# A change to a kernel

A Trainium2 kernel in raw Bass. Each change is traced through the code before it is run; then its result is given, and at the end why.

## The inputs

From the reference program:

~~~python
kernel_name = 'mk_flamingo_gated_d1_seqx_r4_439fe1'
~~~

The reference program's inputs, by name, type and shape:

~~~text
x: float32 [8, 256, 512]
ctx_2048: float32 [8, 256, 512]
g_xattn: float32 [1]
g_ffn: float32 [1]
L0_xattn_Wq: float32 [1024, 512]
L0_xattn_Wk: float32 [512, 128]
L0_xattn_Wv: float32 [512, 128]
L0_xattn_Wsk: float32 [512, 128]
L0_xattn_Wsv: float32 [512, 128]
L0_xattn_Wo: float32 [512, 512]
L0_ffn_w_router: float32 [512, 128]
L0_ffn_w_gate: float32 [512, 2048]
L0_ffn_w_up: float32 [512, 2048]
L0_ffn_w_down: float32 [256, 512]
L0_ffn_amplitudes: float32 [128, 8, 2]
L0_ffn_expert_scale: float32 [128]
L0_ffn_shared_w_gate: float32 [512, 512]
L0_ffn_shared_w_up: float32 [512, 512]
L0_ffn_shared_w_down: float32 [512, 512]
~~~

## The kernel

This version passes the check below. Parts that the changes do not touch are left out, as marked.

~~~python
from contextlib import ExitStack
import numpy as np
import concourse.bass as bass
from concourse import mybir
ALU = mybir.AluOpType
ACT = mybir.ActivationFunctionType
AX = mybir.AxisListType
F32 = mybir.dt.float32
F32R = mybir.dt.float32r
P = 128
B, T, HID = 8, 256, 512
H, HK = 32, 8
G = H // HK
D = HID // H
W = 64
NB = T // W
HC = HID // P
TB = T // P
NT = B * TB
UNITS = HK * NB
GROUPS = B * HK
LN_EPS = 1e-5
PASSES = (("hi", "hi"), ("lo", "hi"), ("hi", "lo"))
PARTS = len(PASSES)
DATA, FINE, TOP = W, W + PARTS * D, W + PARTS * D + 2
ROWS = TOP + 2
MASKED = -float(2.0 ** 100)
E, TOPK, KB, FI = 128, 4, 8, 256
FS = 512
FFN_EPS = 1e-8
NG = 4
GT = B * T // NG
TOK = B * T
NS, NE = FS // P, KB * FI // P
SHARED, SDOWN, EXPERT = 1, 1 + NS, 3 + NS
DOWN = EXPERT + NE
HALF = FI // P
TILES = GT // P
# ... lines 39 to 77 stand in the diff
    base = -(-nc.sbuf_base // 64) * 64
    KIB = 1024
    def at(name, where, shape, dt=F32):
        return nc.alloc_sbuf_tensor_at(name, shape, dt, offset=base + where)
    def ps(name, shape):
        return ctx.enter_context(nc.psum_tensor(name, shape, F32))
    def sem(name):
        return ctx.enter_context(nc.semaphore(name))
    WQ = {h: at(f"wq_{h}", n * 16 * KIB, [P, 2 * HC, HID], F32R) for n, h in enumerate(("hi", "lo"))}
    WKV = {h: at(f"wkv_{h}", (32 + n * 8) * KIB, [P, 4, HC, P], F32R) for n, h in enumerate(("hi", "lo"))}
    AT = {h: at(f"actT_{h}", (48 + n * 8) * KIB, [P, 2 * HC, T], F32R) for n, h in enumerate(("hi", "lo"))}
    QS = at("q_stack", 64 * KIB, [P, HK, 2, NB, 2 * W], F32R)
    KS = at("k_stack", 96 * KIB, [P, HK, 2, NB, 2 * W], F32R)
    Q = {h: at(f"qT_{h}", (128 + n * 4) * KIB, [P, 2, NB, 2, W], F32R) for n, h in enumerate(("hi", "lo"))}
# ... lines 92 to 98 stand in the diff
    OT = {h: at(f"oT_{h}", (184 + n * 4) * KIB, [P, TB, HC, P], F32R) for n, h in enumerate(("hi", "lo"))}
    O = at("o_rows", 192 * KIB, [P, TB, HID])
    OS = at("oT_sums", 196 * KIB, [P, T])
    VA = at("v_ones", 197 * KIB, [P, NB, HK, 2 * D])
    X1 = at("x1_rows", 201 * KIB, [P, TB, HID])
    NMT = {h: at(f"max_{h}", (212 + n) * KIB, [HK, 2, P], F32R) for n, h in enumerate(("hi", "lo"))}
    XT = {h: at(f"xnT_{h}", n * 32 * KIB, [P, HC, TOK], F32R) for n, h in enumerate(("hi", "lo"))}
    big = at("big", 64 * KIB, [P, 4, TOK])
    hT = big[:, :, :]
    mixed, cB = big[:, 0:2, :], big[:, 2:4, :]
    SG = at("silu_gate", 96 * KIB, [P, 2, GT])
    logitsT = at("logitsT", 100 * KIB, [P, NG, GT])
    BS = at("basis", 100 * KIB, [P, 2, GT])
    PR_ = at("probs", 108 * KIB, [P, NT, E + 4])
# ... lines 113 to 127 left out
    ident = at("ident", 205 * KIB, [P, P])
    onehot, slopes = at("onehot", 205 * KIB + 512, [P, W]), at("slopes", 205 * KIB + 768, [P, HK, 2, 2])
    key_rows = at("key_rows", 206 * KIB, [P, 2, W])
# ... lines 131 to 137 left out
    gates, tg = little("gates", [P, 2]), little("tanh_gates", [P, 2])
    RI = little("inv_sums", [P, TB, G])
    amp, amp2, mix = little("amp", [P, KB, 2]), little("amp2", [P, KB]), little("mix", [P, KB])
    escale, mix_sum = little("escale", [P, 1]), little("mix_sum", [P, 1])
# ... lines 142 to 147 stand in the diff
    ST = ps("ps_scoresT", [P, 2, 2, 4 * W])
    POB = ps("ps_o", [P, 2, T])
    PNM = ps("ps_o_max", [P, 2, T])
    PO, PN, PM = POB[:, 0, :], PNM[:, 0, :], PNM[0:HK, 1, 0:P]
    PG = SA[:, :, :, :].rearrange("p s h n -> p s (h n)")
    PU = ST[:, :, :, :].rearrange("p s h n -> p s (h n)")
    PC = [POB[:, :, :].rearrange("p h n -> p (h n)"), PNM[:, :, :].rearrange("p h n -> p (h n)")]
    ident_in, consts_in, gates_in = sem("ident_in"), sem("consts_in"), sem("gates_in")
    ctx_in, x_in, x1_in = sem("ctx_in"), sem("x_in"), sem("x1_in")
    stage_in = [sem(f"stage_in{n}") for n in range(8)]
    weights_hi, weights_dve, weights_pool = sem("weights_hi"), sem("weights_dve"), sem("weights_pool")
    ones_set, tg_done, q_rows_set, k_rows_set = sem("ones_set"), sem("tg_done"), sem("q_rows_set"), sem("k_rows_set")
    dve_chain, pool_chain = sem("dve_chain"), sem("pool_chain")
    stats_done, rstd_done, xn_done = sem("stats_done"), sem("rstd_done"), sem("xn_done")
    prep_t, prep_hi = sem("prep_t"), sem("prep_hi")
# ... lines 163 to 169 stand in the diff
    oT_mm, oT_hi, wo_mm, x1_st, x1_ag, x1_rt, x1_n = (
        sem("oT_mm"), sem("oT_hi"), sem("wo_mm"), sem("x1_st"), sem("x1_ag"), sem("x1_rt"), sem("x1_n"))
    xT_mm, xT_hi, x1_kept, xT_kept = sem("xT_mm"), sem("xT_hi"), sem("x1_kept"), sem("xT_kept")
    xT_in = [sem(f"xT_in{q}") for q in range(NG - 1)]
# ... lines 174 to 184 left out
    x_t = a["x"].rearrange("b (t p) d -> p b t d", p=P)
# ... lines 186 to 193 left out
    halves = [kv_half(0), kv_half(1)]
# ... lines 195 to 199 left out
    FIRST_Q, FIRST_V, FIRST_O = 2, 2 + 2 * HC, 4 + 2 * HC
    BY_DVE = FIRST_V
# ... lines 202 to 205 left out
    def wait_split(eng, n):
        if n < BY_DVE:
            eng.wait_ge(weights_dve, n + 1)
        else:
            eng.wait_ge(weights_pool, n - BY_DVE + 1)
# ... lines 211 to 213 left out
    def passed(*job):
        return JOBS[job] + 1
    def tile_columns(i):
        src, t = i // TB, i % TB
# ... lines 218 to 227 left out
    def cols(w, n):
        return w.rearrange("(c p) n -> p c n", p=P)[:, :, n * P:(n + 1) * P]
# ... lines 230 to 245 left out
        return DL[h][:, s].rearrange("p (c j) n -> p c (j n)", c=HALF)
    def down_bank(t):
        return PJ[:, t % 2, :] if t // 2 % 2 == 0 else PC[t % 2]
# ... lines 249 to 258 stand in the diff
            dst = stage[:, n % 8, :]
# ... lines 260 to 298 stand in the diff
                sp.dma_start(QS[TOP + j:TOP + j + 1, n % HK].rearrange("p a i n -> p (a i) n").bitcast(F32),
                             NMT[h][:, n % 2, :].bitcast(F32)).then_inc(max_in[n % HK], 16)
        def load(idx, first, second):
            if idx >= 2:
                sp.wait_ge(w_lo, (idx - 1) * 2)
            for dst, src in zip(raw_places(idx), (first, second)):
# ... lines 305 to 355 stand in the diff
        load_shared(3)
        def spread_row(k):
            if k < 2:
# ... lines 359 to 385 left out
    def _(pool):
# ... lines 387 to 399 left out
        def x_roots(b):
            pool.wait_ge(stats_done, TB * (b + 1))
            inverse_roots(mv, ve, rstd, tmp, b).then_inc(rstd_done, 1)
        def x1_roots(b):
            pool.wait_ge(x1_ag, TB * (b + 1))
            inverse_roots(x1_mv, x1_ve, x1_rstd, x1_tmp, b).then_inc(x1_rt, 1)
        def weights_low(n):
            pool.wait_ge(weights_hi, n + 1)
            pool.tensor_tensor(halves[n][1]["lo"], staged(n), halves[n][1]["hi"].bitcast(F32),
                               ALU.subtract).then_inc(weights_pool, 1)
        def split_lo(idx):
            pool.wait_ge(w_hi, idx * 2 + 2)
            for src, hi, lo in zip(raw_places(idx), split_places("hi", idx), split_places("lo", idx)):
                pool.tensor_tensor(lo, src, hi.bitcast(F32), ALU.subtract).then_inc(w_lo, 1)
# ... lines 414 to 446 stand in the diff
            for t in range(NG):
                pool.wait_ge(basis_done, e * NG + t + 1)
                if e == 2 or e == 3:
                    pool.wait_ge(basis_done, (e - HALF) * NG + t + 1)
                dst = mixed[:, e % HALF, group_columns(t)]
# ... lines 452 to 458 left out
    def _(act):
        def weights_high(n):
            act.wait_ge(stage_in[n % 8], 16 * (n // 8) + 16)
            act.activation(halves[n][1]["hi"], staged(n), ACT.Copy).then_inc(weights_hi, 1)
        def key_rows_out(g):
            act.activation(KS[:, g].rearrange("p v j (s w) -> p v (j s) w", s=2),
                           key_rows[:].unsqueeze(2).broadcast_to([P, 2, NB * 2, W]), ACT.Copy).then_inc(k_rows_set, 1)
        def prep_high(b, i):
            act.wait_ge(prep_t, 4 * b + i + 1)
# ... lines 468 to 480 stand in the diff
        def max_high(n):
            act.wait_ge(nm_t, n + 1)
            act.activation(NMT["hi"][:, n % 2, :], PM, ACT.Copy).then_inc(nm_hi, 1)
        def exponentials(n):
            g, j = n // NB, n % NB
            act.wait_ge(st_mm, n + 1)
            if j == 0 and g >= 2:
                act.wait_ge(pv_mm, g - 1)
# ... lines 489 to 492 left out
        def pv_out(n):
            act.wait_ge(pv_mm, n + 1)
            if n >= 1:
                act.wait_ge(o_turned, n)
            act.activation(OS[:], PO, ACT.Copy).then_inc(oT_out, 1)
# ... lines 498 to 502 left out
        def x_high(b, t):
            act.wait_ge(xT_mm, TB * b + t + 1)
            act.activation(xT_place("hi", b, t), chunks(PJ[:, bank("x", b, t), :]), ACT.Copy).then_inc(xT_hi, 1)
        def split_hi(idx, used=None):
# ... lines 507 to 511 left out
        def logits_high(q):
            act.wait_ge(router_mm, q + 1)
            act.activation(logitsT[:, q, :], PG[:, q % 2 if q < 3 else 0, :], ACT.Copy).then_inc(logits_out, 1)
        def silu(q):
            act.wait_ge(gate_mm, q + 1)
# ... lines 517 to 536 stand in the diff
        act.activation(tg[:], gates[:], ACT.Tanh).then_inc(tg_done, 1)
# ... lines 538 to 577 stand in the diff
            if q == 7:
                split_hi(SHARED + 2, (up_mm, used[0, 3] + 1))
            if q == 8:
                split_hi(SHARED + 3, (up_mm, used[1, 3] + 1))
# ... lines 582 to 594 left out
            act.activation(DL["hi"][:, t % 2], at_tile(hT, t), ACT.Copy).then_inc(sd_hi, 1)
# ... lines 596 to 630 left out
    def _(dve):
# ... lines 632 to 647 left out
        def weights_low(n):
            dve.wait_ge(weights_hi, n + 1)
            dve.tensor_tensor(halves[n][1]["lo"], staged(n), halves[n][1]["hi"].bitcast(F32),
                              ALU.subtract).then_inc(weights_dve, 1)
        def prep_low(b, i):
            dve.wait_ge(prep_hi, 4 * b + i + 1)
            dve.tensor_tensor(AT["lo"][tile_columns(i)], chunks(PJ[:, bank("prep", b, i), :]),
# ... lines 655 to 663 stand in the diff
            dve.tensor_tensor(Q["lo"][:, r // 2, :, r % 2, :],
                              PJ[:, bank("q", b, r), 0:T].rearrange("p (i w) -> p i w", i=NB),
                              Q["hi"][:, r // 2, :, r % 2, :].bitcast(F32), ALU.subtract).then_inc(pj_done, 1)
        def v_out(b):
            dve.wait_ge(v_mm, b + 1)
            dve.tensor_copy(VT[:, b % 2].rearrange("p j s w -> p s j w"),
                            PJ[:, bank("v", b, 0), :].rearrange("p (s j w) -> p s j w", s=2, j=NB)).then_inc(pj_done, 1)
# ... lines 671 to 674 left out
            dve.tensor_copy(VA[:, :, :, 0:D], PJ[:, bank("turn_v", b, 0), :].rearrange(
                "p (j g d) -> p j g d", j=NB, g=HK)).then_inc(pj_done, 1)
        def maxima(n):
# ... lines 678 to 681 left out
            keys = 4 * W if i else 2 * W
            dve.tensor_reduce(NM[:, g % 2].rearrange("p (a i) -> p a i", a=2)[:, :, i], SA[:, n % 2, :, 0:keys],
                              AX.X, ALU.max, negate=True).then_inc(max_done, 1)
        def max_low(n):
            dve.wait_ge(nm_hi, n + 1)
            dve.tensor_tensor(NMT["lo"][:, n % 2, :], PM, NMT["hi"][:, n % 2, :].bitcast(F32),
                              ALU.subtract).then_inc(nm_lo, 1)
        def norm(n):
            b, g = divmod(n, HK)
            dve.wait_ge(o_turned, n + 1)
            v = PN.rearrange("p (t r e) -> p t r e", t=TB, r=G)
            dve.reciprocal(RI[:], v[:, :, :, D]).then_inc(inv_done, 1)
# ... lines 694 to 699 left out
        def rows_low(b, t):
            dve.wait_ge(oT_hi, TB * b + t + 1)
            dve.tensor_tensor(OT["lo"][:, t], chunks(PJ[:, bank("rows", b, t), :]),
                              OT["hi"][:, t].bitcast(F32), ALU.subtract).then_inc(pj_done, 1)
# ... lines 704 to 709 left out
            dve.scalar_tensor_tensor(out=X1[:, t, :], in0=PJ[:, bank("wo", b, t), :], scalar=tg[:, 0:1],
                                     in1=X1[:, t, :], op0=ALU.mult, op1=ALU.add).then_inc(pj_done, 1)
# ... lines 712 to 721 left out
        def x_low(b, t):
            dve.wait_ge(xT_hi, TB * b + t + 1)
            dve.tensor_tensor(xT_place("lo", b, t), chunks(PJ[:, bank("x", b, t), :]),
                              xT_place("hi", b, t).bitcast(F32), ALU.subtract).then_inc(pj_done, 1)
        def times(q, dst):
            dve.wait_ge(silu_done, q + 1)
            dve.wait_ge(up_mm, q + 1)
            return dve.tensor_tensor(dst, PU[:, q % 2, :], SG[:, q % 2, :], ALU.mult).then_inc(prod_done, 1)
        def shared_times(q):
            n, t = TILES_S[q]
# ... lines 732 to 790 stand in the diff
            link(dve.tensor_tensor(amp[:], amp[:], amp[:], ALU.mult))
            link(dve.tensor_tensor(amp2[:], amp[:, :, 0], amp[:, :, 1], ALU.add))
# ... lines 793 to 844 left out
            dve.tensor_tensor(DL["lo"][:, t % 2], at_tile(hT, t), DL["hi"][:, t % 2].bitcast(F32),
                              ALU.subtract).then_inc(sd_lo, 1)
# ... lines 847 to 870 left out
            dve.tensor_tensor(pair_part("lo", p % 2), pair_rows(p), pair_part("hi", p % 2).bitcast(F32),
                              ALU.subtract).then_inc(d_lo, 1)
# ... lines 873 to 885 left out
    def _(pe):
        def product(out, stat, mov, cs, before=None):
# ... lines 888 to 921 left out
        def queries(b, r):
            dst = take_bank("q", b, r)
            product(dst[:, 0:T], lambda h, c: WQ[h][:, c, r * P:(r + 1) * P], lambda h, c: AT[h][:, c, :], range(2 * HC),
                    (lambda c: wait_split(pe, FIRST_Q + c)) if b == 0 and r == 0 else None).then_inc(q_mm, 1)
        def turn_v(b):
            dst = take_bank("turn_v", b, 0)
            pe.wait_ge(pj_done, passed("v", b, 0))
            for j in range(NB):
                ins = pe.transpose(dst[:, j * P:(j + 1) * P], VT[:, b % 2, j].rearrange("p s w -> p (s w)"), ident[:])
            ins.then_inc(v_turned, 1)
        def scores(n):
# ... lines 933 to 940 stand in the diff
            keys = KS[0:TOP, g].rearrange("p v j n -> p (v j) n")[:, i:i + 3 * blocks - 2:3, :]
            for c in range(2):
                ins = pe.matmul(SA[:, n % 2, c, 0:blocks * 2 * W], QS[0:TOP, g, c, i, :], keys, start=True, stop=True)
            ins.then_inc(s_mm, 1)
        def turn_max(n):
# ... lines 946 to 953 stand in the diff
            g, j = divmod(u, NB)
            if j == 0:
                pe.wait_ge(max_in[g], 32 * (b + 1))
# ... lines 957 to 962 left out
        def times_v(n):
# ... lines 964 to 968 left out
            for j in range(NB):
                cols_j = min(2 * W, T - j * W)
                for r in range(G):
                    ins = pe.matmul(PO[32 * r:32 * r + 2 * D, j * W:j * W + cols_j], VA[:, j, g, :],
                                    PT[:, n % 2, 2 * j:2 * j + cols_j // W, r, :],
                                    start=j == 0, stop=j == NB - 1, skip_group_check=True)
            ins.then_inc(pv_mm, 1)
        def turn_o(n):
# ... lines 977 to 983 stand in the diff
        def turn_rows(b, t):
            dst = take_bank("rows", b, t)
            pe.wait_ge(o_done, HK * (b + 1))
# ... lines 987 to 989 left out
        def times_wo(b, t):
            dst = take_bank("wo", b, t)
            pe.wait_ge(pj_done, passed("rows", b, t))
            product(dst, lambda h, c: OT[h][:, t, c, :], lambda h, c: WO[h][:, c, :], range(HC)).then_inc(wo_mm, 1)
# ... lines 994 to 1028 left out
        def shared_gate_up(q):
            n, t = TILES_S[q]
            pe.wait_ge(w_lo, 2 * (SHARED + n) + 2)
            gate_up(q, (SHARED + n) % 2, t)
# ... lines 1033 to 1035 left out
        for src in range(2):
            ins = keys_values("k", 0, src, 0)
        ins.then_inc(k_mm, 1)
        for r in range(G):
            queries(0, r)
# ... lines 1041 to 1089 stand in the diff
                pe.wait_ge(pj_done, len(JOBS))
            if q >= 2:
                pe.wait_ge(logits_in, q - 1)
# ... lines 1093 to 1156 left out
    onehot, per_head = np.zeros((P, W), np.float32), np.zeros((P, H), np.float32)
# ... lines 1158 to 1185 left out
~~~

## The check

Each version is built for the chip and then run in the instruction-level simulator with its race detector on. The run must end, and the outputs must be finite and agree with the reference within bounds. A version can fail by a data race, a semaphore race, a deadlock, NaN or inf, wrong values, a read of memory that it has not written, or a refusal by the build. The simulator fills memory that was never written with NaN and refuses most reads of bytes that still belong to an earlier tile.

## Change 1, to the kernel above

~~~diff
--- before.py
+++ after.py
@@ -39,39 +39,40 @@
 PAIRS = NT // 2
 LAST = NE - 1
 SPILLED = B - 2
-LAG = 12
-NM_TURN, PV, PV_OUT, TURN_O, NORM = 6, LAG + 5, LAG + 6, LAG + 8, LAG + 9
-PREP, V_PROJ, K_PROJ, TURN_V = (0, 2, 4, 6), (8, 9), (10, 11), 14
-Q_PROJ, TURN_ROWS, TIMES_WO, TURN_X = (16, 20, 22, 25), (18, 19), (21, 23), (28, 29)
-STATS, NORMALISE = (12, 13), (15, 16)
-X1_ROOTS, X1_NORMALISE = 25, 27
-STACK_K = tuple(4 * g + LAG + 4 for g in range(HK))
-STACK_Q = tuple(max(4 * g + LAG + 4, 27 + g // 2) for g in range(HK))
+LAG = 14
+NM_TURN, PV, PV_OUT, TURN_O, NORM = 5, LAG + 5, LAG + 6, LAG + 9, LAG + 10
+TURNS_BETWEEN = (TURN_O - NM_TURN) // NB
+LOAD_ROWS, STATS, NORMALISE = -59, (-48, -47), (-38, -37)
+PREP, K_PROJ, Q_PROJ, V_PROJ = (-32, -31, -30, -29), (-27, -26), (-24, -22, -20, -18), (-4, -3)
+KEEP_K, KEEP_Q = K_PROJ[1] + 2, Q_PROJ[3] + 2
+TURN_V, TURN_ROWS, TIMES_WO, TURN_X = 16, (53, 54), (56, 58), (63, 64)
+LOAD_X1, X1_ROOTS, X1_NORMALISE, KEEP_X = 42, 59, (62, 63), 67
+PAIRED = HK // 2
+STACK_K = tuple(4 * g + LAG + 4 - UNITS for g in range(HK))
+STACK_Q = tuple(8 * p + LAG + 8 - UNITS for p in range(PAIRED))
 END = B * UNITS
-SLOTS = END + UNITS
+SLOTS = END + UNITS + 6
+def due(n, offset, first=0):
+    b, rest = divmod(n - offset, UNITS)
+    return b if rest == 0 and first <= b < B else None
+def group_due(n, offset):
+    g, rest = divmod(n - offset, NB)
+    return g if rest == 0 and 0 <= g < GROUPS else None
 TILES_S = [(n, t) for n in (0, 1) for t in range(3)] + [(0, 3), (1, 3)] + [(n, t) for n in (2, 3) for t in range(4)]
-ROUTER_AT = {0: 0, 2: 1, 4: 2, 30: 3}
-SHARED_AT = {13: 0, 15: 1, 19: 2, 22: 3, 25: 4, 27: 5}
+ROUTER_AT = {0: 0, 3: 1, 6: 2, 34: 3}
+SHARED_AT = {15: 0, 17: 1, 20: 2, 23: 3, 25: 4, 28: 5}
 FIRST_TILES = len(SHARED_AT)
 def projections():
     order = [("prep", 0, i) for i in range(4)] + [("k", 0, 0)] + [("q", 0, r) for r in range(G)] + [("v", 0, 0)]
+    order += [("prep", 1, i) for i in range(4)] + [("k", 1, 0)]
+    kinds = [("prep", PREP, 2), ("k", K_PROJ[1:], 2), ("q", Q_PROJ, 1), ("v", V_PROJ[1:], 1), ("turn_v", (TURN_V,), 0),
+             ("rows", TURN_ROWS, 0), ("wo", TIMES_WO, 0), ("x", TURN_X, 0)]
     for n in range(SLOTS):
-        b, s = divmod(n, UNITS)
-        if b + 1 < B:
-            if s in PREP:
-                order.append(("prep", b + 1, PREP.index(s)))
-            if s == V_PROJ[1]:
-                order.append(("v", b + 1, 0))
-            if s == K_PROJ[1]:
-                order.append(("k", b + 1, 0))
-            if s in Q_PROJ:
-                order.append(("q", b + 1, Q_PROJ.index(s)))
-        if b < B and s == TURN_V:
-            order.append(("turn_v", b, 0))
-        if b >= 1:
-            for name, at in (("rows", TURN_ROWS), ("wo", TIMES_WO), ("x", TURN_X)):
-                if s in at:
-                    order.append((name, b - 1, at.index(s)))
+        for kind, offsets, first in kinds:
+            for i, offset in enumerate(offsets):
+                b = due(n, offset, first)
+                if b is not None:
+                    order.append((kind, b, i))
     return {job: n for n, job in enumerate(order)}
 def build(nc, a, out):
     ctx = ExitStack()
@@ -92,7 +93,7 @@
     VT = at("vT", 136 * KIB, [P, 2, NB, 2, W])
     CTX = at("ctx_rows", 140 * KIB, [P, TB, HID])
     XN = at("xn_rows", 144 * KIB, [P, TB, HID])
-    K = {"hi": at("kT_hi", 148 * KIB, [P, 2, NB, 2, W], F32R), "lo": at("kT_lo", 208 * KIB, [P, 2, NB, 2, W], F32R)}
+    K = {h: at(f"kT_{h}", (148 + n * 2) * KIB, [P, NB, 2, W], F32R) for n, h in enumerate(("hi", "lo"))}
     WO = {h: at(f"wo_{h}", (152 + n * 8) * KIB, [P, HC, HID], F32R) for n, h in enumerate(("hi", "lo"))}
     PT = at("probsT", 168 * KIB, [P, 2, 2 * NB, G, W])
     stage = at("w_stage", 168 * KIB, [P, 8, HID])
@@ -142,6 +143,8 @@
     per_tile = {n: little(n, [P, NT]) for n in ("row_max", "row_sum", "row_inv", "top_sum", "top_inv")}
     x1_kept_d = nc.dram_tensor("x1_kept", (B, T, HID), F32).ap().rearrange("b (t p) d -> p b t d", p=P)
     xT_kept_d = nc.dram_tensor("xT_kept", (SPILLED, 2, P, HC, T), F32).ap()
+    q_kept_d = nc.dram_tensor("q_kept", (2, HK, PARTS, D, 2 * NB * 2 * W), F32).ap()
+    k_kept_d = nc.dram_tensor("k_kept", (2, HK, PARTS, D, NB * 2 * W), F32).ap()
     c_rows = nc.dram_tensor("coeff_rows", (KB, TOK), F32).ap()
     PJ = ps("ps_proj", [P, 2, HID])
     SA = ps("ps_scores", [P, 2, 2, 4 * W])
@@ -163,7 +166,9 @@
     q_mm, k_mm, v_mm, q_hi, k_hi = sem("q_mm"), sem("k_mm"), sem("v_mm"), sem("q_hi"), sem("k_hi")
     pj_done = sem("pj_done")
     v_turned = sem("v_turned")
-    k_in, q_in, max_in = ([sem(f"{n}_in{g}") for g in range(HK)] for n in ("k", "q", "max"))
+    k_kept, q_kept = sem("k_kept"), sem("q_kept")
+    k_in, max_in = ([sem(f"{n}_in{g}") for g in range(HK)] for n in ("k", "max"))
+    q_in = [sem(f"q_in{p}") for p in range(PAIRED)]
     s_mm, max_done, nm_t, nm_hi, nm_lo = sem("s_mm"), sem("max_done"), sem("nm_t"), sem("nm_hi"), sem("nm_lo")
     st_mm, exp_done, pv_mm, oT_out, o_turned, inv_done, o_done = (
         sem("st_mm"), sem("exp_done"), sem("pv_mm"), sem("oT_out"), sem("o_turned"), sem("inv_done"), sem("o_done"))
@@ -249,10 +254,10 @@
     block = ctx.enter_context(nc.Block())
     @block.sync
     def _(sp):
+        sp.dma_start(XN[:], x_t[:, 0]).then_inc(x_in, 16)
+        sp.dma_start(ident[:], a["identity"]).then_inc(ident_in, 16)
         sp.dma_start(CTX[:], ctx_t[:, 0]).then_inc(ctx_in, 16)
-        sp.dma_start(ident[:], a["identity"]).then_inc(ident_in, 16)
-        sp.dma_start(XN[:], x_t[:, 0]).then_inc(x_in, 16)
-        for n in range(len(halves)):
+        def weight(n):
             if n >= 8:
                 wait_split(sp, n - 8)
             src = halves[n][0]
@@ -260,39 +265,38 @@
             if len(src.shape) == 3:
                 dst = chunks(dst)
             sp.dma_start(dst, src).then_inc(stage_in[n % 8], 16)
-            if n == 1:
-                for dst, src in ((onehot[:], a["onehot"]), (slopes[:], a["slopes"]), (key_rows[:], a["key_rows"])):
-                    sp.dma_start(dst, src).then_inc(consts_in, 16)
-            if n == 9:
-                for dst, src in ((gates[:, 0:1], a["g_xattn"].partition_broadcast(P)),
-                                 (gates[:, 1:2], a["g_ffn"].partition_broadcast(P)),
-                                 (amp[:], a["L0_ffn_amplitudes"]),
-                                 (escale[:], a["L0_ffn_expert_scale"].rearrange("(e o) -> e o", o=1))):
-                    sp.dma_start(dst, src).then_inc(gates_in, 16)
         def load_rows(b):
             sp.wait_ge(prep_t, 4 * b)
+            sp.dma_start(XN[:], x_t[:, b]).then_inc(x_in, 16)
             sp.dma_start(CTX[:], ctx_t[:, b]).then_inc(ctx_in, 16)
-            sp.dma_start(XN[:], x_t[:, b]).then_inc(x_in, 16)
+        def keep_k(b):
+            sp.wait_ge(pj_done, passed("k", b, 0))
+            for j, (_, part) in enumerate(PASSES):
+                sp.dma_start(k_kept_d[b % 2, :, j], K[part][:].rearrange("p j s w -> p (j s w)").bitcast(F32)
+                             ).then_inc(k_kept, 16)
+        def keep_q(b):
+            sp.wait_ge(pj_done, passed("q", b, G - 1))
+            for j, (part, _) in enumerate(PASSES):
+                sp.dma_start(q_kept_d[b % 2, :, j], Q[part][:].rearrange("p a i r w -> p (a i r w)").bitcast(F32)
+                             ).then_inc(q_kept, 16)
         def stack_k(b, g):
-            sp.wait_ge(pj_done, passed("k", b, 0))
+            sp.wait_ge(k_kept, 16 * PARTS * (b + 1))
             if b == 0:
                 sp.wait_ge(k_rows_set, g + 1)
             else:
                 sp.wait_ge(st_mm, (b - 1) * UNITS + NB * (g + 1))
-            for j, (_, part) in enumerate(PASSES):
-                src = K[part][g * D:(g + 1) * D, b % 2].rearrange("p j s w -> p (j s w)")
-                sp.dma_start(KS[DATA + j * D:DATA + (j + 1) * D, g].rearrange("p v j n -> p v (j n)").bitcast(F32),
-                             src.unsqueeze(1).broadcast_to([D, 2, NB * 2 * W]).bitcast(F32)).then_inc(k_in[g], 16)
-        def stack_q(b, g):
-            sp.wait_ge(pj_done, passed("q", b, G - 1))
+            rows = k_kept_d[b % 2, g].rearrange("j d n -> (j d) n")
+            sp.dma_start(KS[DATA:FINE, g].rearrange("p v j n -> p v (j n)").bitcast(F32),
+                         rows.unsqueeze(1).broadcast_to([PARTS * D, 2, NB * 2 * W])).then_inc(k_in[g], 16)
+        def stack_q(b, p):
+            gs = slice(2 * p, 2 * p + 2)
+            sp.wait_ge(q_kept, 16 * PARTS * (b + 1))
             if b == 0:
-                sp.wait_ge(q_rows_set, 2 * (g + 1))
+                sp.wait_ge(q_rows_set, 4 * (p + 1))
             else:
-                sp.wait_ge(st_mm, (b - 1) * UNITS + NB * (g + 1))
-            for j, (part, _) in enumerate(PASSES):
-                sp.dma_start(QS[DATA + j * D:DATA + (j + 1) * D, g].rearrange("p a i n -> p (a i n)").bitcast(F32),
-                             Q[part][g * D:(g + 1) * D].rearrange("p a i r w -> p (a i r w)").bitcast(F32)
-                             ).then_inc(q_in[g], 16)
+                sp.wait_ge(st_mm, (b - 1) * UNITS + 2 * NB * (p + 1))
+            sp.dma_start(QS[DATA:FINE, gs].rearrange("p g a i n -> p g (a i n)").bitcast(F32),
+                         q_kept_d[b % 2, gs].rearrange("g j d n -> (j d) g n")).then_inc(q_in[p], 16)
         def stack_max(n):
             sp.wait_ge(nm_lo, n + 1)
             for j, h in enumerate(("hi", "lo")):
@@ -305,51 +309,79 @@
                 sp.dma_start(dst.rearrange("p (c n) -> p c n", c=src.shape[1]), src).then_inc(raw_in[idx % 2], 16)
         def load_shared(n):
             load(SHARED + n, cols(a["L0_ffn_shared_w_gate"], n), cols(a["L0_ffn_shared_w_up"], n))
+        for n in range(FIRST_O):
+            weight(n)
+            if n == 1:
+                for dst, src in ((onehot[:], a["onehot"]), (slopes[:], a["slopes"]), (key_rows[:], a["key_rows"])):
+                    sp.dma_start(dst, src).then_inc(consts_in, 16)
         load_rows(1)
+        keep_k(0)
+        for n in range(FIRST_O, len(halves)):
+            weight(n)
         for g in range(HK):
             stack_k(0, g)
-            stack_q(0, g)
+        keep_q(0)
+        for p in range(PAIRED):
+            stack_q(0, p)
+        keep_k(1)
+        for dst, src in ((gates[:, 0:1], a["g_xattn"].partition_broadcast(P)),
+                         (gates[:, 1:2], a["g_ffn"].partition_broadcast(P)),
+                         (amp[:], a["L0_ffn_amplitudes"]),
+                         (escale[:], a["L0_ffn_expert_scale"].rearrange("(e o) -> e o", o=1))):
+            sp.dma_start(dst, src).then_inc(gates_in, 16)
         for n in range(SLOTS):
-            b, s = divmod(n, UNITS)
-            if n >= NM_TURN + 1 and (n - NM_TURN - 1) % NB == 0 and (n - NM_TURN - 1) // NB < GROUPS:
-                stack_max((n - NM_TURN - 1) // NB)
-            for at_slot, stack in ((STACK_K, stack_k), (STACK_Q, stack_q)):
-                for g in range(HK):
-                    if n >= at_slot[g] and (n - at_slot[g]) % UNITS == 0 and (n - at_slot[g]) // UNITS + 1 < B:
-                        stack((n - at_slot[g]) // UNITS + 1, g)
-            if s == PREP[3] + 2 and b + 2 < B:
-                load_rows(b + 2)
-            if b >= 1:
-                if s == 8:
-                    if b >= 2:
-                        sp.wait_ge(xT_mm, TB * (b - 1))
-                    sp.dma_start(X1[:], x_t[:, b - 1]).then_inc(x1_in, 16)
-                for t in range(TB):
-                    if s == TIMES_WO[t] + 2:
-                        sp.wait_ge(pj_done, passed("wo", b - 1, t))
-                        sp.dma_start(x1_kept_d[:, b - 1, t], X1[:, t, :]).then_inc(x1_kept, 16)
-            if b >= 2 and s == 0 and b - 2 < SPILLED:
-                sp.wait_ge(pj_done, passed("x", b - 2, TB - 1))
+            m = group_due(n, NM_TURN + 1)
+            if m is not None:
+                stack_max(m)
+            b = due(n, KEEP_K, 2)
+            if b is not None:
+                keep_k(b)
+            b = due(n, KEEP_Q, 1)
+            if b is not None:
+                keep_q(b)
+            for g in range(HK):
+                b = due(n, STACK_K[g], 1)
+                if b is not None:
+                    stack_k(b, g)
+            for p in range(PAIRED):
+                b = due(n, STACK_Q[p], 1)
+                if b is not None:
+                    stack_q(b, p)
+            b = due(n, LOAD_ROWS, 2)
+            if b is not None:
+                load_rows(b)
+            b = due(n, LOAD_X1)
+            if b is not None:
+                if b >= 1:
+                    sp.wait_ge(xT_mm, TB * b)
+                sp.dma_start(X1[:], x_t[:, b]).then_inc(x1_in, 16)
+            for t in range(TB):
+                b = due(n, TIMES_WO[t] + 2)
+                if b is not None:
+                    sp.wait_ge(pj_done, passed("wo", b, t))
+                    sp.dma_start(x1_kept_d[:, b, t], X1[:, t, :]).then_inc(x1_kept, 16)
+            b = due(n, KEEP_X)
+            if b is not None and b < SPILLED:
+                sp.wait_ge(pj_done, passed("x", b, TB - 1))
                 for j, h in enumerate(("hi", "lo")):
-                    sp.dma_start(xT_kept_d[b - 2, j].rearrange("p c n -> p (c n)"),
+                    sp.dma_start(xT_kept_d[b, j].rearrange("p c n -> p (c n)"),
                                  OT[h][:, :, :, :].rearrange("p t c n -> p (t c n)").bitcast(F32)).then_inc(xT_kept, 16)
-            if b == B - 1:
-                if s == 13:
-                    for g in range(HK):
-                        sp.wait_ge(q_in[g], 48 * B)
-                    router = cols(a["L0_ffn_w_router"], 0)
-                    load(0, router[:, 0:2], router[:, 2:4])
-                    load_shared(0)
-                if s >= 14 and s < 14 + SPILLED:
-                    m = s - 14
-                    sp.wait_ge(pj_done, passed("q", B - 1, G - 1))
-                    sp.wait_ge(xT_kept, 32 * (m + 1))
-                    for j, h in enumerate(("hi", "lo")):
-                        sp.dma_start(XT[h][:, :, m * T:(m + 1) * T].bitcast(F32), xT_kept_d[m, j]).then_inc(xT_in[m // 2], 16)
-                if s == 24:
-                    load_shared(1)
-                if s == 28:
-                    load_shared(2)
+            s = n - (END - UNITS)
+            if s == 1:
+                sp.wait_ge(q_kept, 16 * PARTS * B)
+                router = cols(a["L0_ffn_w_router"], 0)
+                load(0, router[:, 0:2], router[:, 2:4])
+                load_shared(0)
+            if 14 <= s < 14 + SPILLED:
+                m = s - 14
+                sp.wait_ge(pj_done, passed("v", B - 1, 0))
+                sp.wait_ge(xT_kept, 32 * (m + 1))
+                for j, h in enumerate(("hi", "lo")):
+                    sp.dma_start(XT[h][:, :, m * T:(m + 1) * T].bitcast(F32), xT_kept_d[m, j]).then_inc(xT_in[m // 2], 16)
+            if s == 24:
+                load_shared(1)
+            if s == 28:
+                load_shared(2)
         sp.wait_ge(xT_mm, NT)
         sp.wait_ge(x1_kept, 16 * NT)
         sp.dma_start(X[:, :, :].rearrange("p (b t) d -> p b t d", t=TB), x1_kept_d).then_inc(all_in, 16)
@@ -414,33 +446,37 @@
         link(pool.memset(half[:], -0.5))
         x_roots(0)
         pool.wait_ge(consts_in, 48)
-        for g in range(HK):
+        def query_rows(g):
             for c in range(2):
                 pool.tensor_tensor(QS[:, g, c].rearrange("p i (r w) -> p i r w", r=2),
                                    onehot[:].unsqueeze(1).unsqueeze(1).broadcast_to([P, NB, 2, W]),
                                    slopes[:, g, c].unsqueeze(1).unsqueeze(3).broadcast_to([P, NB, 2, W]),
                                    ALU.mult).then_inc(q_rows_set, 1)
-            if g == 3:
-                weights_low(FIRST_V)
-                weights_low(FIRST_V + 1)
+        for g in range(4):
+            query_rows(g)
+        weights_low(FIRST_V)
+        weights_low(FIRST_V + 1)
+        x_roots(1)
+        for g in range(4, HK):
+            query_rows(g)
         pool.memset(VA[:], 1.0).then_inc(ones_set, 1)
         for n in range(FIRST_O, len(halves)):
             weights_low(n)
-        x_roots(1)
         for n in range(SLOTS):
-            b, s = divmod(n, UNITS)
-            if s == STATS[1] + 1 and b + 2 < B:
-                x_roots(b + 2)
-            if b >= 1 and s == X1_ROOTS:
-                x1_roots(b - 1)
-            if b == B - 1:
-                if s == 19:
-                    split_lo(0)
-                if s == 21:
-                    split_lo(SHARED)
-                if s == 31:
-                    split_lo(SHARED + 1)
-            if b == B and s == LAG:
+            b = due(n, STATS[1] + 1, 2)
+            if b is not None:
+                x_roots(b)
+            b = due(n, X1_ROOTS)
+            if b is not None:
+                x1_roots(b)
+            s = n - (END - UNITS)
+            if s == 19:
+                split_lo(0)
+            if s == 21:
+                split_lo(SHARED)
+            if s == 31:
+                split_lo(SHARED + 1)
+            if n == END + LAG:
                 pool.wait_ge(st_mm, END)
                 pool.memset(PR_[:, :, E:E + 4], -5.0).then_inc(pads_set, 1)
         def add_up(e):
@@ -468,13 +504,14 @@
             act.activation(AT["hi"][tile_columns(i)], chunks(PJ[:, bank("prep", b, i), :]), ACT.Copy).then_inc(prep_hi, 1)
         def k_high(b):
             act.wait_ge(k_mm, b + 1)
-            act.activation(K["hi"][:, b % 2].rearrange("p j s w -> p s j w"),
+            if b >= 1:
+                act.wait_ge(k_kept, 16 * PARTS * b)
+            act.activation(K["hi"][:].rearrange("p j s w -> p s j w"),
                            PJ[:, bank("k", b, 0), :].rearrange("p (s j w) -> p s j w", s=2, j=NB),
                            ACT.Copy).then_inc(k_hi, 1)
         def q_high(b, r):
             if b >= 1 and r == 0:
-                for g in range(HK):
-                    act.wait_ge(q_in[g], 48 * b)
+                act.wait_ge(q_kept, 16 * PARTS * b)
             act.wait_ge(q_mm, G * b + r + 1)
             act.activation(Q["hi"][:, r // 2, :, r % 2, :],
                            PJ[:, bank("q", b, r), 0:T].rearrange("p (i w) -> p i w", i=NB), ACT.Copy).then_inc(q_hi, 1)
@@ -517,20 +554,28 @@
             if q >= 2:
                 act.wait_ge(prod_done, q - 1)
             act.activation(SG[:, q % 2, :], PG[:, q % 2, :], ACT.Silu).then_inc(silu_done, 1)
-        for n in range(2):
+        prep_high(0, 0)
+        prep_high(0, 1)
+        for n in range(3):
             weights_high(n)
+        prep_high(0, 2)
+        prep_high(0, 3)
+        for n in range(3, 7):
+            weights_high(n)
+        k_high(0)
+        for n in range(7, FIRST_V):
+            weights_high(n)
+        act.wait_ge(consts_in, 48)
+        for r in range(G):
+            key_rows_out(2 * r)
+            key_rows_out(2 * r + 1)
+            q_high(0, r)
+            if r == 1:
+                weights_high(FIRST_V)
+                weights_high(FIRST_V + 1)
         for i in range(4):
-            prep_high(0, i)
-        for n in range(2, FIRST_V):
-            weights_high(n)
-            if n == 2:
-                act.wait_ge(consts_in, 48)
-            key_rows_out(n - 2)
-        k_high(0)
-        weights_high(FIRST_V)
-        weights_high(FIRST_V + 1)
-        for r in range(G):
-            q_high(0, r)
+            prep_high(1, i)
+        k_high(1)
         for n in range(FIRST_O, len(halves)):
             weights_high(n)
         act.wait_ge(gates_in, 64)
@@ -538,40 +583,44 @@
         for n in range(BY_DVE, len(halves)):
             wait_split(act, n)
         for n in range(SLOTS):
-            b, s = divmod(n, UNITS)
-            if 0 <= s - 1 and b + 1 < B:
-                if s - 1 in PREP:
-                    prep_high(b + 1, PREP.index(s - 1))
-                if s - 1 == K_PROJ[1]:
-                    k_high(b + 1)
-                if s - 1 in Q_PROJ:
-                    q_high(b + 1, Q_PROJ.index(s - 1))
-            if b >= 1:
-                for t in range(TB):
-                    if s - 1 == TURN_ROWS[t]:
-                        rows_high(b - 1, t)
-                    if s - 1 == TURN_X[t]:
-                        x_high(b - 1, t)
+            for i in range(4):
+                b = due(n, PREP[i] + 1, 2)
+                if b is not None:
+                    prep_high(b, i)
+            b = due(n, K_PROJ[1] + 1, 2)
+            if b is not None:
+                k_high(b)
+            for i in range(G):
+                b = due(n, Q_PROJ[i] + 1, 1)
+                if b is not None:
+                    q_high(b, i)
+            for t in range(TB):
+                b = due(n, TURN_ROWS[t] + 1)
+                if b is not None:
+                    rows_high(b, t)
+                b = due(n, TURN_X[t] + 1)
+                if b is not None:
+                    x_high(b, t)
             if LAG <= n < END + LAG:
                 exponentials(n - LAG)
-            if n >= NM_TURN and (n - NM_TURN) % NB == 0 and (n - NM_TURN) // NB < GROUPS:
-                max_high((n - NM_TURN) // NB)
-            if n >= PV_OUT and (n - PV_OUT) % NB == 0 and (n - PV_OUT) // NB < GROUPS:
-                pv_out((n - PV_OUT) // NB)
-            if b == B - 1:
-                if s == 18:
-                    split_hi(0)
-                if s == 20:
-                    for g in range(HK):
-                        act.wait_ge(k_in[g], 48 * B)
-                    split_hi(SHARED)
-                if s == 30:
-                    split_hi(SHARED + 1)
-            if b == B:
-                if s - 1 in ROUTER_AT:
-                    logits_high(ROUTER_AT[s - 1])
-                if s - 1 in SHARED_AT:
-                    silu(SHARED_AT[s - 1])
+            m = group_due(n, NM_TURN)
+            if m is not None:
+                max_high(m)
+            m = group_due(n, PV_OUT)
+            if m is not None:
+                pv_out(m)
+            s = n - (END - UNITS)
+            if s == 18:
+                split_hi(0)
+            if s == 20:
+                act.wait_ge(k_kept, 16 * PARTS * B)
+                split_hi(SHARED)
+            if s == 30:
+                split_hi(SHARED + 1)
+            if n - 1 - END in ROUTER_AT:
+                logits_high(ROUTER_AT[n - 1 - END])
+            if n - 1 - END in SHARED_AT:
+                silu(SHARED_AT[n - 1 - END])
         used = {(n, t): q for q, (n, t) in enumerate(TILES_S)}
         for q in range(FIRST_TILES, len(TILES_S)):
             silu(q)
@@ -655,9 +704,9 @@
                               AT["hi"][tile_columns(i)].bitcast(F32), ALU.subtract).then_inc(pj_done, 1)
         def k_low(b):
             dve.wait_ge(k_hi, b + 1)
-            dve.tensor_tensor(K["lo"][:, b % 2].rearrange("p j s w -> p s j w"),
+            dve.tensor_tensor(K["lo"][:].rearrange("p j s w -> p s j w"),
                               PJ[:, bank("k", b, 0), :].rearrange("p (s j w) -> p s j w", s=2, j=NB),
-                              K["hi"][:, b % 2].bitcast(F32).rearrange("p j s w -> p s j w"), ALU.subtract
+                              K["hi"][:].bitcast(F32).rearrange("p j s w -> p s j w"), ALU.subtract
                               ).then_inc(pj_done, 1)
         def q_low(b, r):
             dve.wait_ge(q_hi, G * b + r + 1)
@@ -732,59 +781,79 @@
             times(q, hT[:, n, group_columns(t)])
         row_stats(0, 0)
         row_stats(0, 1)
+        prep_low(0, 0)
+        prep_low(0, 1)
+        weights_low(0)
         normalise(0, 0)
         normalise(0, 1)
-        weights_low(0)
         weights_low(1)
-        for i in range(4):
-            prep_low(0, i)
-        for n in range(2, BY_DVE):
+        weights_low(2)
+        prep_low(0, 2)
+        prep_low(0, 3)
+        for n in range(3, 7):
             weights_low(n)
         k_low(0)
+        for n in range(7, BY_DVE):
+            weights_low(n)
         for r in range(G):
             q_low(0, r)
+            if r == 1:
+                row_stats(1, 0)
+                row_stats(1, 1)
         v_out(0)
-        row_stats(1, 0)
-        row_stats(1, 1)
         normalise(1, 0)
         normalise(1, 1)
+        for i in range(4):
+            prep_low(1, i)
+        k_low(1)
         for n in range(SLOTS):
-            b, s = divmod(n, UNITS)
             if n < END:
                 maxima(n)
-            if b + 1 < B:
-                if s - 1 in PREP:
-                    prep_low(b + 1, PREP.index(s - 1))
-                if s - 1 == V_PROJ[1]:
-                    v_out(b + 1)
-                if s - 1 == K_PROJ[1]:
-                    k_low(b + 1)
-                if s - 1 in Q_PROJ:
-                    q_low(b + 1, Q_PROJ.index(s - 1))
-            if b < B and s - 1 == TURN_V:
+            for i in range(4):
+                b = due(n, PREP[i] + 1, 2)
+                if b is not None:
+                    prep_low(b, i)
+            b = due(n, K_PROJ[1] + 1, 2)
+            if b is not None:
+                k_low(b)
+            for i in range(G):
+                b = due(n, Q_PROJ[i] + 1, 1)
+                if b is not None:
+                    q_low(b, i)
+            b = due(n, V_PROJ[1] + 1, 1)
+            if b is not None:
+                v_out(b)
+            b = due(n, TURN_V + 1)
+            if b is not None:
                 v_turned_out(b)
-            if b >= 1:
-                for t in range(TB):
-                    if s - 1 == TURN_ROWS[t]:
-                        rows_low(b - 1, t)
-                    if s - 1 == TIMES_WO[t]:
-                        residual(b - 1, t)
-                    if s == X1_NORMALISE + t - 0:
-                        x1_normalise(b - 1, t)
-                    if s - 1 == TURN_X[t]:
-                        x_low(b - 1, t)
-            if n >= NM_TURN and (n - NM_TURN) % NB == 0 and (n - NM_TURN) // NB < GROUPS:
-                max_low((n - NM_TURN) // NB)
-            if n >= NORM and (n - NORM) % NB == 0 and (n - NORM) // NB < GROUPS:
-                norm((n - NORM) // NB)
-            if b + 2 < B:
-                for t in range(TB):
-                    if s == STATS[t]:
-                        row_stats(b + 2, t)
-                    if s == NORMALISE[t]:
-                        normalise(b + 2, t)
-            if b == B and s - 1 in SHARED_AT:
-                shared_times(SHARED_AT[s - 1])
+            for t in range(TB):
+                b = due(n, TURN_ROWS[t] + 1)
+                if b is not None:
+                    rows_low(b, t)
+                b = due(n, TIMES_WO[t] + 1)
+                if b is not None:
+                    residual(b, t)
+                b = due(n, TURN_X[t] + 1)
+                if b is not None:
+                    x_low(b, t)
+                b = due(n, X1_NORMALISE[t])
+                if b is not None:
+                    x1_normalise(b, t)
+            m = group_due(n, NM_TURN)
+            if m is not None:
+                max_low(m)
+            m = group_due(n, NORM)
+            if m is not None:
+                norm(m)
+            for t in range(TB):
+                b = due(n, STATS[t], 2)
+                if b is not None:
+                    row_stats(b, t)
+                b = due(n, NORMALISE[t], 2)
+                if b is not None:
+                    normalise(b, t)
+            if n - 1 - END in SHARED_AT:
+                shared_times(SHARED_AT[n - 1 - END])
         probs = PR_[:, :, 0:E]
         def mixture():
             dve.wait_ge(gates_in, 64)
@@ -933,8 +1002,8 @@
             b, u = divmod(n, UNITS)
             g, i = divmod(u, NB)
             if i == 0:
-                pe.wait_ge(k_in[g], 48 * (b + 1))
-                pe.wait_ge(q_in[g], 48 * (b + 1))
+                pe.wait_ge(k_in[g], 16 * (b + 1))
+                pe.wait_ge(q_in[g // 2], 16 * (b + 1))
             if n >= 2:
                 pe.wait_ge(max_done, n - 1)
             blocks = 2 if i else 1
@@ -946,8 +1015,8 @@
             pe.wait_ge(max_done, NB * (n + 1))
             if n >= 1:
                 pe.wait_ge(nm_lo, n)
-            if n >= 4:
-                pe.wait_ge(o_done, n - 3)
+            if n > TURNS_BETWEEN:
+                pe.wait_ge(o_done, n - TURNS_BETWEEN)
             pe.transpose(PM, NM[:, n % 2, :], ident[:]).then_inc(nm_t, 1)
         def scores_turned(n):
             b, u = divmod(n, UNITS)
@@ -977,7 +1046,7 @@
             pe.wait_ge(oT_out, n + 1)
             if n >= 1:
                 pe.wait_ge(o_done, n)
-            pe.wait_ge(nm_lo, min(n + 4, GROUPS))
+            pe.wait_ge(nm_lo, min(n + TURNS_BETWEEN + 1, GROUPS))
             for t in range(TB):
                 ins = pe.transpose(PN[:, t * P:(t + 1) * P], OS[:, t * P:(t + 1) * P], ident[:])
             ins.then_inc(o_turned, 1)
@@ -1041,49 +1110,67 @@
         for src in range(2):
             ins = keys_values("v", 0, src, FIRST_V)
         ins.then_inc(v_mm, 1)
+        for i in range(4):
+            prep(1, i)
+        for src in range(2):
+            ins = keys_values("k", 1, src, 0)
+        ins.then_inc(k_mm, 1)
         for n in range(SLOTS):
-            b, s = divmod(n, UNITS)
             if n < END:
                 scores(n)
             if LAG <= n < END + LAG:
                 scores_turned(n - LAG)
-            if n >= NM_TURN and (n - NM_TURN) % NB == 0 and (n - NM_TURN) // NB < GROUPS:
-                turn_max((n - NM_TURN) // NB)
-            if n >= PV and (n - PV) % NB == 0 and (n - PV) // NB < GROUPS:
-                times_v((n - PV) // NB)
-            if n >= TURN_O and (n - TURN_O) % NB == 0 and (n - TURN_O) // NB < GROUPS:
-                turn_o((n - TURN_O) // NB)
-            if b + 1 < B:
-                if s in PREP:
-                    prep(b + 1, PREP.index(s))
-                if s in V_PROJ:
-                    ins = keys_values("v", b + 1, V_PROJ.index(s), FIRST_V)
-                    if s == V_PROJ[1]:
+            m = group_due(n, NM_TURN)
+            if m is not None:
+                turn_max(m)
+            m = group_due(n, PV)
+            if m is not None:
+                times_v(m)
+            m = group_due(n, TURN_O)
+            if m is not None:
+                turn_o(m)
+            for i in range(4):
+                b = due(n, PREP[i], 2)
+                if b is not None:
+                    prep(b, i)
+            for src in range(2):
+                b = due(n, K_PROJ[src], 2)
+                if b is not None:
+                    ins = keys_values("k", b, src, 0)
+                    if src == 1:
+                        ins.then_inc(k_mm, 1)
+            for i in range(G):
+                b = due(n, Q_PROJ[i], 1)
+                if b is not None:
+                    queries(b, i)
+            for src in range(2):
+                b = due(n, V_PROJ[src], 1)
+                if b is not None:
+                    ins = keys_values("v", b, src, FIRST_V)
+                    if src == 1:
                         ins.then_inc(v_mm, 1)
-                if s in K_PROJ:
-                    ins = keys_values("k", b + 1, K_PROJ.index(s), 0)
-                    if s == K_PROJ[1]:
-                        ins.then_inc(k_mm, 1)
-                if s in Q_PROJ:
-                    queries(b + 1, Q_PROJ.index(s))
-            if b < B and s == TURN_V:
+            b = due(n, TURN_V)
+            if b is not None:
                 turn_v(b)
-            if b >= 1:
-                for t in range(TB):
-                    if s == TURN_ROWS[t]:
-                        turn_rows(b - 1, t)
-                    if s == TIMES_WO[t]:
-                        if b == 1 and t == 0:
-                            for m in range(FIRST_O, len(halves)):
-                                wait_split(pe, m)
-                        times_wo(b - 1, t)
-                    if s == TURN_X[t]:
-                        turn_x(b - 1, t)
-            if b == B:
-                if s in ROUTER_AT:
-                    router(ROUTER_AT[s])
-                if s in SHARED_AT:
-                    shared_gate_up(SHARED_AT[s])
+            for t in range(TB):
+                b = due(n, TURN_ROWS[t])
+                if b is not None:
+                    turn_rows(b, t)
+            for t in range(TB):
+                b = due(n, TIMES_WO[t])
+                if b is not None:
+                    if b == 0 and t == 0:
+                        for m in range(FIRST_O, len(halves)):
+                            wait_split(pe, m)
+                    times_wo(b, t)
+            for t in range(TB):
+                b = due(n, TURN_X[t])
+                if b is not None:
+                    turn_x(b, t)
+            if n - END in ROUTER_AT:
+                router(ROUTER_AT[n - END])
+            if n - END in SHARED_AT:
+                shared_gate_up(SHARED_AT[n - END])
         def turn_logits(q):
             pe.wait_ge(logits_out, q + 1)
             if q == 0:
~~~

### Trace

1. Hunks in order.
- Constants: LAG 14, NM_TURN 5, TURN_O 23, NORM 24, negative offsets, `due`, `group_due`, a new JOBS order.
- K becomes one batch deep: hi at 148 KiB, lo at 150 KiB.
- DRAM `q_kept_d` and `k_kept_d`, semaphores `k_kept` and `q_kept`, and `q_in` per pair.
- SP: new prologue, `keep_k`, `keep_q`, stacks read from DRAM, new slot dispatch.
- Pool, ACT, DVE, PE: prologue reordered and slots dispatched by `due`.
- PE waits: k_in and q_in 16*(b+1), and TURNS_BETWEEN in `turn_max` and `turn_o` (bank PNM).

2. Sizes and slots. HK=8, NB=4, D=16, UNITS=32, END=256, SLOTS=294. K takes 4*2*64*4 = 2048 bytes per half, so the pair fills 148 to 152 KiB and stops where WO begins. The last `TURN_X` falls at 7*32+64 = 288, inside 294. TURN_X[1] and PREP[0] share a slot modulo 32; PE, ACT and DVE all take prep first, as `kinds` does. The job numbers agree.

3. Does single-buffered K get overwritten early? `k_high(b)` has `act.wait_ge(k_kept, 16 * PARTS * b)`, which is 48 for b=1 and equals the three DMAs of `keep_k(0)`. `keep_k(b)` waits for `passed("k", b, 0)`, which follows `k_low(b)`. Only one batch of increments can be in flight, so the full count is unambiguous. Q has the same form. Closed by that wait.

4. DRAM reuse with `b % 2`. `keep_k(2)` waits for pj_done from k(2), projected at PE slot 38. PE passed scores(28) before that, whose `k_in[7]` wait covers the last `stack_k(0, g)` read. Q(2) runs from slot 40, after every pair's q_in wait. The reads are over before the second writes.

5. Operand shapes. The `keep_k` source is [128,512] and its destination [8,16,512]: equal counts, with partition g*16+d mapping to (g,d). The earlier `stack_max` also pairs [1,8,128] with [8,128]. `stack_q` moves [48,2,1024] on both sides. `stack_k` broadcasts [48,2,512] on its source, which may repeat.

6. QS and KS overwrites. stack_k(1,0) at slot 18 waits st_mm 4; unit 3 is turned at slot 17. stack_q(1,0) at slot 22 waits st_mm 8; unit 7 is turned at slot 21. Scores of batch 1 start at 32. These are neither early nor deadlocked.

7. Prologue. SP's weight(8..11) need splits 0..3. DVE reaches weights_low(3) after prep_low(0,3), and no wait there needs a later SP item except x rows and identity, which are issued first. load_rows(1) needs prep_t 4. row_stats(1) follows q_low(0,1) and needs only load_rows(1). PE's prep(1) follows v(0), so `prep_high(1, i)` cannot overwrite AT under v(0)'s reads. `prep` and `tile_columns` are partly left out; which source is tile 0 is not settled by printed lines.

8. Bank PNM holds both PN and PM. turn_max(m) runs at slot 4m+5 and turn_o(k) at 4k+23. Before turn_max(m) come turn_o up to m-5, needing o_done m-4; the code waits `n - TURNS_BETWEEN` = n-4. Before turn_o(n) come turn_max up to n+4, needing nm_lo n+5; the code waits n+5. The two users stay apart.

9. NMT has two slots, `NMT["hi"][:, n % 2, :]`. ACT's `max_high(n)` waits only `nm_t, n + 1`, then writes. DVE's `max_low(n)` waits only `nm_hi`. The DMAs of `stack_max(n - 2)` read that same slot. What shows those DMAs are complete before the write? Their completion goes to `max_in[n % HK]`, and in the printed code the wait on it is PE's `pe.wait_ge(max_in[g], 32 * (b + 1))` in `scores_turned`, at the first unit of a group.

10. In the earlier version that unit of group n-2 ran at 4(n-2)+12 = 4n+4, and turn_max(n) at 4n+6. PE therefore passed the max_in wait before producing nm_t n+1, and the reuse was ordered. Now the unit runs at 4(n-2)+14 = 4n+6 and turn_max(n) at 4n+5. The order is reversed.

11. First trip, n=2. SP issues stack_max(0) at its slot 6, reading NMT slot 0. turn_max(2) is at PE slot 13; scores_turned(0), with the max_in[0] wait, is at slot 14. `max_high(2)` at ACT slot 13 writes NMT slot 0 after nm_t 3. Is there another path? turn_max(2) waits max_done 12 and nm_lo 2, with no o_done since 2 > 4 is false. None depends on max_in[0]. ACT at slot 13 has run no exponentials, since LAG is 14.

12. Middle trip, n=10: turn_max at slot 45 needs group 8's DMA. ACT's exponentials(31) at slot 45 waits st_mm 32, whose last unit belongs to group 7. o_done 6 is older still. Group 8's first turned unit is at slot 46. Last trip, n=63: slot 257 against group 61's slot 258. The slot order is the same every time. SP's waits bear on issuing only, and the Trainium skill's DMA page says an author's ordering for a DMA is its completion semaphore. No printed wait supplies it here; `max_low(2)` has the same gap for the lo slot.

13. Remaining places, briefly. VA: v_turned_out(b) at 32b+17 follows times_v of the previous batch at 32b+15 through PE order and v_turned. O: turn_rows at 32b+53 and +54 precede turn_o at 32b+55, which gates the next norm. XT loads wait for v(7), the last reader of AT and WKV. These hold.

14. Weighing: the certain fault is the lost order between the `stack_max(n-2)` reads and the `max_high(n)` and `max_low(n)` writes of NMT, first met at n=2. The DMA is issued several slots earlier, so values might come out right in time, but nothing orders the pair and a race detector should report it. No cycle or refusal was found before it. The forecast is a data race in SBUF.

Verdict before the run: it fails with a data race (chance of passing: 6 in 100).

### Result

The version failed with a data race.

~~~text
RaceCondition: Single-core race (core 0)
WRITE(max_hi_74) without proper synchronization with prior op READ(max_hi_74) that updates max_in0 to 16, but this WRITE only waited on max_in0 >= 0. The prior op is SDMA packets on HWDGE queue of SP (qSPDynamicHW) engines 0,1,2,3,4,5,6,7 (#51 on engine 0).
Prior Instruction I-216 :  SP DMACopy wait:S[nm_lo]>=1 out=[dt.float32@q_stack_55_set+933888:[[8192, 1], [128, 8], [1, 128]]] in=[dt.float32@max_hi_74_set:[[256, 8], [1, 1], [1, 128]]] queue=qSPDynamicHW mode=Copy oob_is_err=True cce_op=AluOpType.bypass single_packet=False ant_dge_precooked=False  update:S[max_in0]+=16
Current Instruction I-1455 : ACT Activation wait:S[nm_t]>=3 out=[dt.float32r@max_hi_74_set:[[256, 8], [1, 128]]] in=[dt.float32@ps_o_max_set+256:[[512, 8], [1, 128]], 0, 1, 0] func=ActivationFunctionType.Copy  update:S[nm_hi]++1
~~~

## Trying a fix

Steps 9 to 11 found this: I-1455 is `max_high(2)`, waiting only `nm_t` 3, and I-216 is the hi-part DMA of `stack_max(0)`, updating `max_in0` to 16. One wait in `max_high` also covers `max_low`, through `nm_hi`.

~~~diff
--- before.py
+++ after.py
@@ -517,4 +517,6 @@
                            PJ[:, bank("q", b, r), 0:T].rearrange("p (i w) -> p i w", i=NB), ACT.Copy).then_inc(q_hi, 1)
         def max_high(n):
+            if n >= 2:
+                act.wait_ge(max_in[(n - 2) % HK], 32 * ((n - 2) // HK + 1))
             act.wait_ge(nm_t, n + 1)
             act.activation(NMT["hi"][:, n % 2, :], PM, ACT.Copy).then_inc(nm_hi, 1)
~~~

The count 32 per batch covers both DMAs of group n-2. SP issues them at slot 4n-2, before ACT's slot 4n+5, and they need only `nm_lo` n-1, so no cycle appears. The next increments of that semaphore follow `max_high(n + 6)`, hence this wait. The remaining risk is a second fault in the large reordering, hidden because the run stopped at slot 13; left-out lines keep that open. Chance of passing: 77 in 100.

The patched version passed the check.

The run confirms that the wait closes the reported race, and the check finds no second fault; the patched version was not run on a chip. It cures the fault with little more order than two slots need: the hi and lo DMAs of a group share one semaphore, so `max_high` also waits for the lo part, which only `max_low` needs. It gives up only the freedom of ACT to run ahead of the DMAs of group n-2. In the forecast "they need only `nm_lo` n-1" is false: SP also passes its earlier waits, `stack_k` and `stack_q` among them.

## Why change 1 failed

The rule comes from the Trainium skill's DMA page: a DMA's completion semaphore is the ordering that an author has, so an engine that next writes a buffer that a DMA reads needs that completion behind it. Before the change PE carried it: its `max_in` wait for group n-2 at slot 4n+4 came before `turn_max(n)` at 4n+6. A chip could also be harmed, if a late DMA read the newer maxima; issued at SP slot 6, it may often win.

The trace in hindsight. The forecast was right. Steps 9 to 11 decided it, and their counts hold when recomputed, as do slots 45 and 46 for n=10 and 257 and 258 for n=63 in step 12. Step 7 rests partly on left-out lines and says so about `tile_columns`; it does not mention the `CTX` load, which is also issued ahead of the weights. Step 12's "No printed wait" leaves the left-out lines of `exponentials` open; the message settles it for n=2. The lo-half gap in `max_low(2)` is likely the same race, not reported, and the patched version closes it through `nm_hi`.

To carry over. When a schedule change alters lags, recompute for each rotating buffer whether the wait on the DMA that reads a slot still precedes, on the engine that carries the order, the work that allows the slot's next write.
